# Selective state-space mixer followed by a routed mixture of experts

A Trainium2 kernel in raw Bass, and a series of changes to it. Each change is traced through the code, then its result is given.

The kernel projects and convolves the context, derives per-position step sizes, and runs a state-space scan over 4 batches, 4 channel tiles and 16 states, so `unit` numbers 64 units per batch. For each unit ScalarE writes a decay into `ps[j % 2]`, GpSimd writes `bu[:, j, :]`, and VectorE scans them into `ps[2 + j % 2]` and weighs the result into `prod[:, j, :]`, which TensorE sums in PSUM. For each batch TensorE spreads 32 rows that ScalarE copies into `bc`. A second half normalises the tokens, picks 4 of 16 experts, and accumulates 18 expert blocks into `x2n`. Engines are ordered only by counting semaphores, several of which are preloaded (`SCANS` = 4, `ROWS_USED` = 16, `PRODS_USED` = 4, `ROWS_FREE` = 2) so that the first uses of each buffer pass.

## The inputs

The reference program's inputs, by name, type and shape:

~~~text
x: float32 [4, 512, 512]
ctx_1024: float32 [4, 512, 256]
L0_xattn_in_proj_w: float32 [512, 256]
L0_xattn_conv_w: float32 [512, 1, 4]
L0_xattn_conv_b: float32 [512]
L0_xattn_x_proj_w: float32 [48, 512]
L0_xattn_dt_proj_w: float32 [512, 16]
L0_xattn_dt_proj_b: float32 [512]
L0_xattn_A_log: float32 [512, 16]
L0_xattn_D: float32 [512]
L0_ffn_gate_weight: float32 [16, 512]
L0_ffn_e_score_correction_bias: float32 [16]
L0_ffn_gate_w: float32 [16, 256, 512]
L0_ffn_up_w: float32 [16, 256, 512]
L0_ffn_down_w: float32 [16, 512, 256]
L0_ffn_sh_gate_w: float32 [512, 512]
L0_ffn_sh_up_w: float32 [512, 512]
L0_ffn_sh_down_w: float32 [512, 512]
~~~

## The kernel

This version passes the check below.

~~~python
from contextlib import ExitStack
import concourse.bass as bass
from concourse import mybir
F32 = mybir.dt.float32
BF16 = mybir.dt.bfloat16
ALU = mybir.AluOpType
ACT = mybir.ActivationFunctionType
AX = mybir.AxisListType
P = 128
NB, L, DM = 4, 512, 256
DI = 512
NT = DI // P
NS = 16
R = 16
NTAP = 4
XD = 3 * 2 * NS + R
E, K, NG, EG = 16, 4, 4, 4
F = 256
NW = E + 2
T = NB * L
TT = T // P
EPS = 1e-5
BIG = 3e38
SCALE = 2.5
WCOLS = NT * 2 * F + (F // P) * DI
def mixer_moe(nc, ctxT, xT, x, in_wT, conv_w, conv_b, xp_wT, dt_wT, dt_b, a_log, d_skip,
              router_wT, router_b, lower, upper, glower, gupper, ident_in, rowsel, experts, out):
    ctx = ExitStack()
    with ctx:
        def sb(name, shape, dt=F32):
            return ctx.enter_context(nc.sbuf_tensor(name, shape, dt))
        def sem(name):
            return ctx.enter_context(nc.semaphore(name))
        ident = sb("ident", [P, P])
        diag_d = sb("diag_d", [P, NT, P])
        sel = sb("sel", [96, 2 * NS, P], BF16)
        stack = sb("stack", [96, T], BF16)
        neg_a = sb("neg_a", [P, NT * NS])
        conv_w_s = sb("conv_w_s", [P, NT, NTAP])
        conv_b_s = sb("conv_b_s", [P, NT])
        dt_b_s = sb("dt_b_s", [P, NT])
        d_s = sb("d_s", [P, NT])
        mv = sb("mv", [P, TT, 2])
        st6 = sb("st6", [P, TT, 6])
        rstd = sb("rstd", [P, TT])
        nmr = sb("nmr", [P, TT])
        half = sb("half", [P, TT])
        sx = sb("sx", [P, NT, T])
        step = sb("step", [P, NT, T])
        u = sb("u", [P, NT, T])
        region = sb("region", [P, 2 * NS * L])
        ring = sb("ring", [P, 12 * L])
        lin = region[:, 0:NT * L].rearrange("p (t l) -> p t l", t=NT)
        en = region[:, 4 * L:8 * L].rearrange("p (t l) -> p t l", t=NT)
        wn = region[:, 8 * L:12 * L].rearrange("p (t l) -> p t l", t=NT)
        ln = region[:, 12 * L:16 * L].rearrange("p (t l) -> p t l", t=NT)
        ctx_s = region[:, 16 * L:24 * L].rearrange("p (c l) -> p c l", c=2)
        conv_acc = region[:, 24 * L:28 * L].rearrange("p (t l) -> p t l", t=NT)
        in_w_s = region[:, 28 * L:30 * L].rearrange("p (c e) -> p c e", c=2)
        PADL = L + NTAP
        padded = ring[:, 0:NT * PADL].rearrange("p (t l) -> p t l", t=NT)
        xp_w_s = ring[:, 2080:2080 + NT * XD].rearrange("p (t m) -> p t m", t=NT)
        xd = ring[:, 2560:2560 + L]
        resid = ring[:, 3072:3072 + L]
        dt_w_s = ring[:, 3584:3584 + DI]
        bc = region[:, :].rearrange("p (r l) -> p r l", r=2 * NS)
        bu = ring[:, 0:4 * L].rearrange("p (s l) -> p s l", s=4)
        prod = ring[:, 4 * L:8 * L].rearrange("p (s l) -> p s l", s=4)
        du = ring[:, 8 * L:10 * L].rearrange("p (s l) -> p s l", s=2)
        xt_s = ring[:, 10 * L:12 * L].rearrange("p (s l) -> p s l", s=2)
        x2n = u[:, :, :].rearrange("p t (a b) -> p (t a) b", b=DI)
        xnT = step[:, :, :].rearrange("p t (a b) -> p (t a) b", b=DI)
        xn = ring[:, 0:4 * DI].rearrange("p (s l) -> p s l", s=4)
        sg = ring[:, 4 * L:4 * L + 2 * F].rearrange("p (s f) -> p s f", s=2)
        hh = ring[:, 5 * L:5 * L + 2 * F].rearrange("p (s f) -> p s f", s=2)
        hT = ring[:, 6 * L:6 * L + 2 * F].rearrange("p (s f) -> p s f", s=2)
        rt_w = ring[:, 7 * L:7 * L + NT * E].rearrange("p (t e) -> p t e", t=NT)
        rt_b = ring[:, 7 * L + 64:7 * L + 64 + E]
        small = ring[:, 8 * L:12 * L].rearrange("p (s l) -> p s l", s=8)
        wbuf = region[:, 0:2 * WCOLS].rearrange("p (s c) -> p s c", s=2)
        cmp1 = region[:, 2 * WCOLS:2 * WCOLS + TT * E * E]
        cmp2 = region[:, 2 * WCOLS + TT * E * E:2 * WCOLS + 2 * TT * E * E]
        low_s = sb("low_s", [P, E, E])
        up_s = sb("up_s", [P, E, E])
        glow_s = sb("glow_s", [P, NG, NG])
        gup_s = sb("gup_s", [P, NG, NG])
        gate = sb("gate", [P, TT, NW])
        ps = [ctx.enter_context(nc.psum_tensor(f"bank{i}", [P, L], F32)) for i in range(8)]
        in_ctx, in_inw, in_conv, in_xp, in_dtw, in_a, in_ident, in_sel = (
            sem("in_" + n) for n in ("ctx", "inw", "conv", "xp", "dtw", "a", "ident", "sel"))
        in_x = [sem(f"in_x{b}") for b in range(NB)]
        in_router, in_masks = sem("in_router"), sem("in_masks")
        in_xt = [sem(f"in_xt{s}") for s in range(2)]
        in_w = [sem(f"in_w{s}") for s in range(2)]
        pad_zero, neg_a_done, a_exp, diag_done = sem("pad_zero"), sem("neg_a_done"), sem("a_exp"), sem("diag_done")
        xm_done, xm_copied, conv_step, u_done = sem("xm_done"), sem("xm_copied"), sem("conv_step"), sem("u_done")
        stat6, stats_done, var_eps, rstd_done, nmr_done, gate_done = (
            sem("stat6"), sem("stats_done"), sem("var_eps"), sem("rstd_done"), sem("nmr_done"), sem("gate_done"))
        xd_done, xd_copied, split_step = sem("xd_done"), sem("xd_copied"), sem("split_step")
        dtp_done, lin_copied = sem("dtp_done"), sem("lin_copied")
        en_in, en_done, ln_done, sp_step, step_done = (
            sem("en_in"), sem("en_done"), sem("ln_done"), sem("sp_step"), sem("step_done"))
        row_done, row_copied = sem("row_done"), sem("row_copied")
        da_done, bu_done, scan_done, prod_done, prod_used = (
            sem("da_done"), sem("bu_done"), sem("scan_done"), sem("prod_done"), sem("prod_used"))
        du_done, y_read, x2_done = sem("du_done"), sem("y_read"), sem("x2_done")
        t1_done, t1_copied, st6_c, mv_c, vareps_c, rstd_c = (
            sem("t1_done"), sem("t1_copied"), sem("st6_c"), sem("mv_c"), sem("vareps_c"), sem("rstd_c"))
        xn_done, t2_done, t2_copied, logit_done, exp_done, route = (
            sem("xn_done"), sem("t2_done"), sem("t2_copied"), sem("logit_done"), sem("exp_done"), sem("route"))
        gu_done, sg_done, h_done, ht_done, ht_copied, y_done, acc_done, out_done = (
            sem("gu_done"), sem("sg_done"), sem("h_done"), sem("ht_done"), sem("ht_copied"),
            sem("y_done"), sem("acc_done"), sem("out_done"))
        BANKS_A = NT
        SCANS, PRODS_USED, ROWS_FREE, ROWS_USED = 4, 4, 2, NS
        NSPLIT = 6
        HS, Y0 = 2, TT + 1
        def unit(b, dt, n):
            return b * (NT * NS) + (dt * NS + n)
        def bcols(b):
            return bass.ds(b * L, L)
        block = ctx.enter_context(nc.Block())
        @block.sync
        def _(sp):
            sp.dma_start(in_w_s, in_wT).then_inc(in_inw, 16)
            sp.dma_start(ctx_s, ctxT).then_inc(in_ctx, 16)
            for dst, src in ((conv_w_s, conv_w), (conv_b_s, conv_b), (dt_b_s, dt_b), (d_s, d_skip)):
                sp.dma_start(dst[:], src).then_inc(in_conv, 16)
            sp.dma_start(neg_a[:], a_log).then_inc(in_a, 16)
            for b in range(NB):
                sp.dma_start(sx[:, :, b * L:(b + 1) * L], x[b].rearrange("(t p) l -> p t l", p=P)).then_inc(in_x[b], 16)
            sp.dma_start(xp_w_s, xp_wT).then_inc(in_xp, 16)
            sp.dma_start(dt_w_s[96:96 + R, :], dt_wT).then_inc(in_dtw, 16)
            sp.dma_start(ident[:], ident_in).then_inc(in_ident, 16)
            sp.dma_start(sel[:], rowsel).then_inc(in_sel, 16)
            for dst, src in ((low_s, lower), (up_s, upper), (glow_s, glower), (gup_s, gupper)):
                sp.dma_start(dst[:], src).then_inc(in_masks, 16)
            sp.wait_ge(step_done, 1 + NB)
            with sp.Fori(0, NB) as b:
                for dt in range(NT):
                    sp.wait_ge(x2_done, b * NT + dt + 1)
                    sp.dma_start(xt_s[:, dt % 2, :], xT[:, dt, bcols(b)]).then_inc(in_xt[dt % 2], 16)
            sp.wait_ge(x2_done, 2 + NB * NT)
            sp.dma_start(rt_w, router_wT).then_inc(in_router, 16)
            sp.dma_start(rt_b, router_b).then_inc(in_router, 16)
            with sp.Fori(0, NW // 2) as pair:
                for s in range(2):
                    sp.wait_ge(y_done, Y0 + pair * (2 * TT) + (s - 1) * TT)
                    sp.dma_start(wbuf[:, s, :], experts[bass.ds(pair * 2 + s, 1), :, :].rearrange("a p c -> p (a c)"))\
                        .then_inc(in_w[s], 16)
            for t in range(TT):
                sp.wait_ge(acc_done, HS + (NW - 1) * TT + t + 1)
                sp.dma_start(out[t * P:(t + 1) * P, :], x2n[:, t, :]).then_inc(out_done, 16)
            sp.wait_ge(out_done, 16 * TT)
        @block.tensor
        def _(pe):
            pe.sem_inc(xm_copied, BANKS_A)
            pe.wait_ge(in_inw, 16)
            pe.wait_ge(in_ctx, 16)
            with pe.Fori(0, NB) as b:
                for dt in range(NT):
                    pe.wait_ge(xm_copied, b * NT + dt + 1)
                    for c in range(2):
                        mm = pe.matmul(ps[dt][:], in_w_s[:, c, dt * P:(dt + 1) * P], ctx_s[:, c, bcols(b)],
                                       start=c == 0, stop=c == 1)
                    mm.then_inc(xm_done, 1)
            pe.sem_inc(lin_copied, NT)
            pe.sem_inc(xd_copied, 1)
            pe.wait_ge(in_xp, 16)
            pe.wait_ge(in_dtw, 16)
            pe.wait_ge(u_done, NT + NB * NT)
            pe.wait_ge(xm_copied, BANKS_A + NB * NT)
            with pe.Fori(0, NB) as b:
                pe.wait_ge(xd_copied, b + 1)
                for dt in range(NT):
                    mm = pe.matmul(ps[4][0:XD, :], xp_w_s[:, dt, :], u[:, dt, bcols(b)], start=dt == 0, stop=dt == NT - 1)
                mm.then_inc(xd_done, 1)
                pe.wait_ge(xd_copied, b + 2)
                for dt in range(NT):
                    pe.wait_ge(lin_copied, b * NT + dt + 1)
                    pe.matmul(ps[dt][:], dt_w_s[96:96 + R, dt * P:(dt + 1) * P], xd[96:96 + R, :],
                              start=True, stop=True).then_inc(dtp_done, 1)
            pe.wait_ge(in_ident, 16)
            pe.wait_ge(in_sel, 16)
            pe.wait_ge(diag_done, NT)
            pe.wait_ge(lin_copied, NT + NB * NT)
            pe.wait_ge(split_step, 1 + NSPLIT * NB)
            pe.sem_inc(row_copied, ROWS_FREE)
            def spread(b, n):
                for k in range(2):
                    pe.wait_ge(row_copied, b * (2 * NS) + 2 * n + k + 1)
                    pe.matmul(ps[6 + k][:], sel[:, k * NS + n, :], stack[:, bcols(b)], start=True, stop=True)\
                        .then_inc(row_done, 1)
            def skip(b, dt):
                pe.wait_ge(y_read, b * NT + dt + 1)
                pe.matmul(ps[4 + dt % 2][:], diag_d[:, dt, :], u[:, dt, bcols(b)], start=True, stop=False,
                          skip_group_check=True)
            def add(b, dt, n, j, last=False):
                pe.wait_ge(prod_done, ROWS_USED + unit(b, dt, n) + 1)
                pe.matmul(ps[4 + dt % 2][:], ident[:], prod[:, j, :], start=False, stop=last,
                          skip_group_check=True).then_inc(prod_used, 1)
            with pe.Fori(0, NB) as b:
                lag = 4
                for n in range(NS):
                    spread(b, n)
                    if n == 0:
                        skip(b, 0)
                    if n >= lag:
                        add(b, 0, n - lag, (n - lag) % 4)
                for n in range(NS - lag, NS):
                    add(b, 0, n, n % 4)
                for dt in range(1, NT):
                    skip(b, dt)
                    with pe.Fori(0, NS // 4) as i:
                        for j in range(4):
                            add(b, dt, i * 4 + j, j)
            pe.wait_ge(x2_done, 2 + NB * NT)
            for t in range(TT):
                if t >= 4:
                    pe.wait_ge(t1_copied, t - 3)
                for c in range(NT):
                    mm = pe.transpose(ps[t % 4][:, c * P:(c + 1) * P], sx[:, c, t * P:(t + 1) * P], ident[:])
                mm.then_inc(t1_done, 1)
            pe.wait_ge(in_router, 32)
            pe.wait_ge(t1_copied, TT)
            def logits(t):
                pe.wait_ge(t2_copied, t + 1)
                for c in range(NT):
                    mm = pe.matmul(ps[0][:, t * E:(t + 1) * E], xnT[:, t, c * P:(c + 1) * P], rt_w[:, c, :],
                                   start=c == 0, stop=c == NT - 1)
                mm.then_inc(logit_done, 1)
            for t in range(TT):
                pe.wait_ge(xn_done, t + 1)
                if t >= 4:
                    pe.wait_ge(t2_copied, t - 3)
                for c in range(NT):
                    mm = pe.transpose(ps[4 + t % 4][:, c * P:(c + 1) * P], xn[:, t % 4, c * P:(c + 1) * P], ident[:])
                mm.then_inc(t2_done, 1)
                if t >= 1:
                    logits(t - 1)
            logits(TT - 1)
            pe.wait_ge(exp_done, 1)
            def up(pair, s, t):
                k = pair * (2 * TT) + s * TT + t
                if t == 0:
                    pe.wait_ge(in_w[s], pair * 16 + 16)
                pe.wait_ge(h_done, k + 1)
                for c in range(NT):
                    mm = pe.matmul(ps[t % 2][:], xnT[:, t, c * P:(c + 1) * P], wbuf[:, s, c * 2 * F:(c + 1) * 2 * F],
                                   start=c == 0, stop=c == NT - 1)
                mm.then_inc(gu_done, 1)
            def turn(pair, s, t):
                k = pair * (2 * TT) + s * TT + t
                pe.wait_ge(h_done, 2 + k + 1)
                pe.wait_ge(ht_copied, k + 1)
                for c in range(F // P):
                    mm = pe.transpose(ps[2 + t % 2][:, c * P:(c + 1) * P], hh[:, t % 2, c * P:(c + 1) * P], ident[:])
                mm.then_inc(ht_done, 1)
            def down(pair, s, t):
                k = pair * (2 * TT) + s * TT + t
                pe.wait_ge(ht_copied, 2 + k + 1)
                pe.wait_ge(acc_done, k + 1)
                for c in range(F // P):
                    o = NT * 2 * F + c * DI
                    mm = pe.matmul(ps[4 + t % 2][:], hT[:, t % 2, c * P:(c + 1) * P], wbuf[:, s, o:o + DI],
                                   start=c == 0, stop=c == F // P - 1)
                mm.then_inc(y_done, 1)
            for s in (h_done, ht_copied, acc_done, ht_done):
                pe.sem_inc(s, HS)
            pe.sem_inc(y_done, Y0)
            with pe.Fori(0, NW // 2) as pair:
                order = [(s, t) for s in range(2) for t in range(TT)]
                for i in range(len(order) + 2):
                    if i < len(order):
                        up(pair, *order[i])
                    if 1 <= i <= len(order):
                        turn(pair, *order[i - 1])
                    if i >= 2:
                        down(pair, *order[i - 2])
        @block.scalar
        def _(act):
            act.wait_ge(in_a, 16)
            act.activation(neg_a[:], neg_a[:], ACT.Exp).then_inc(a_exp, 1)
            act.wait_ge(in_conv, 64)
            with act.Fori(0, NB) as b:
                for dt in range(NT):
                    act.wait_ge(xm_done, b * NT + dt + 1)
                    act.wait_ge(conv_step, 1 + b * (NT * NTAP))
                    act.activation(padded[:, dt, NTAP - 1:NTAP - 1 + L], ps[dt][:], ACT.Copy).then_inc(xm_copied, 1)
                for dt in range(NT):
                    act.wait_ge(conv_step, 1 + b * (NT * NTAP) + NT * (NTAP - 1) + dt + 1)
                    act.wait_ge(in_conv, 64)
                    act.activation(u[:, dt, bcols(b)], conv_acc[:, dt, :], ACT.Silu, bias=conv_b_s[:, dt:dt + 1])\
                        .then_inc(u_done, 1)
            act.wait_ge(nmr_done, 1)
            with act.Fori(0, NB) as b:
                for dt in range(NT):
                    act.activation(sx[:, dt, bcols(b)], sx[:, dt, bcols(b)], ACT.Silu,
                                   bias=nmr[:, bass.ds(b * NT + dt, 1)], scale=rstd[:, bass.ds(b * NT + dt, 1)])\
                        .then_inc(gate_done, 1)
            with act.Fori(0, NB) as b:
                act.wait_ge(xd_done, b + 1)
                act.wait_ge(dtp_done, 1 + b * NT)
                act.wait_ge(split_step, 1 + b * NSPLIT)
                act.activation(xd[0:XD, :], ps[4][0:XD, :], ACT.Copy).then_inc(xd_copied, 1)
                act.wait_ge(step_done, 1 + b)
                for dt in range(NT):
                    act.wait_ge(dtp_done, 1 + b * NT + dt + 1)
                    act.activation(lin[:, dt, :], ps[dt][:], ACT.Identity, bias=dt_b_s[:, dt:dt + 1]).then_inc(lin_copied, 1)
                act.wait_ge(en_in, b + 1)
                act.activation(en, en, ACT.Exp).then_inc(en_done, 1)
                act.wait_ge(en_done, b + 1)
                act.activation(ln, en, ACT.Ln, bias=1.0).then_inc(ln_done, 1)
            act.wait_ge(neg_a_done, 1)
            act.wait_ge(step_done, 1 + NB)
            def decay(b, dt, n, j):
                if dt > 0:
                    act.wait_ge(scan_done, SCANS + unit(b, dt, n) - 1)
                act.activation(ps[j % 2][:], step[:, dt, bcols(b)], ACT.Exp,
                               scale=neg_a[:, bass.ds(n + dt * NS, 1)]).then_inc(da_done, 1)
            with act.Fori(0, NB) as b:
                for n in range(NS):
                    for k in range(2):
                        act.wait_ge(row_done, b * (2 * NS) + 2 * n + k + 1)
                        act.wait_ge((bu_done, prod_done)[k], unit(b, 0, n) + 1)
                        if k == 1:
                            act.wait_ge(scan_done, SCANS + unit(b, 0, n) - 1)
                        act.activation(bc[:, k * NS + n, :], ps[6 + k][:], ACT.Copy).then_inc(row_copied, 1)
                    decay(b, 0, n, n % 4)
                for dt in range(1, NT):
                    with act.Fori(0, NS // 4) as i:
                        for j in range(4):
                            decay(b, dt, i * 4 + j, j)
            for t in range(TT):
                act.wait_ge(t1_done, t + 1)
                act.activation(x2n[:, t, :], ps[t % 4][:], ACT.Copy).then_inc(t1_copied, 1)
            for t in range(TT):
                act.wait_ge(t2_done, t + 1)
                act.activation(xnT[:, t, :], ps[4 + t % 4][:], ACT.Copy).then_inc(t2_copied, 1)
            act.wait_ge(logit_done, TT)
            act.activation(small[:, 0, :], ps[0][:, 0:TT * E], ACT.Exp, scale=-1.0).then_inc(exp_done, 1)
            with act.Fori(0, NW // 2) as pair:
                def silu(s, t):
                    k = pair * (2 * TT) + s * TT + t
                    act.wait_ge(gu_done, k + 1)
                    act.wait_ge(h_done, k + 1)
                    act.activation(sg[:, t % 2, :], ps[t % 2][:, 0:F], ACT.Silu).then_inc(sg_done, 1)
                def turned(s, t):
                    k = pair * (2 * TT) + s * TT + t
                    act.wait_ge(ht_done, HS + k + 1)
                    act.wait_ge(y_done, Y0 + k - 1)
                    act.activation(hT[:, t % 2, :], ps[2 + t % 2][:, 0:F], ACT.Copy).then_inc(ht_copied, 1)
                order = [(s, t) for s in range(2) for t in range(TT)]
                for i in range(len(order) + 1):
                    if i < len(order):
                        silu(*order[i])
                    if i >= 1:
                        turned(*order[i - 1])
        @block.gpsimd
        def _(pool):
            pool.memset(half[:], -0.5).then_inc(var_eps, 1)
            pool.wait_ge(stats_done, TT)
            pool.tensor_scalar(rstd[:], mv[:, :, 1], 1.0, EPS, ALU.mult, ALU.add).then_inc(var_eps, 1)
            pool.wait_ge(var_eps, 2)
            pool.tensor_tensor(rstd[:], rstd[:], half[:], ALU.pow).then_inc(rstd_done, 1)
            pool.wait_ge(step_done, 1 + NB)
            pool.sem_inc(bu_done, ROWS_USED)
            def scaled(b, dt):
                pool.wait_ge(bu_done, ROWS_USED + unit(b, dt, 0))
                pool.tensor_tensor(du[:, dt % 2, :], step[:, dt, bcols(b)], u[:, dt, bcols(b)], ALU.mult)\
                    .then_inc(du_done, 1)
            def inject(b, dt, n, j):
                if j == 0:
                    pool.wait_ge(du_done, b * NT + dt + 1)
                if dt == 0:
                    pool.wait_ge(row_copied, ROWS_FREE + b * (2 * NS) + 2 * n + 1)
                pool.wait_ge(scan_done, unit(b, dt, n) + 1)
                pool.tensor_tensor(bu[:, j, :], du[:, dt % 2, :], bc[:, bass.ds(n, 1), :].rearrange("p a l -> p (a l)"),
                                   ALU.mult).then_inc(bu_done, 1)
            with pool.Fori(0, NB) as b:
                scaled(b, 0)
                for n in range(NS):
                    inject(b, 0, n, n % 4)
                for dt in range(1, NT):
                    scaled(b, dt)
                    with pool.Fori(0, NS // 4) as i:
                        for j in range(4):
                            inject(b, dt, i * 4 + j, j)
            pool.wait_ge(mv_c, TT)
            pool.tensor_scalar(rstd[:], mv[:, :, 1], 1.0, EPS, ALU.mult, ALU.add).then_inc(vareps_c, 1)
            pool.wait_ge(vareps_c, 1)
            pool.tensor_tensor(rstd[:], rstd[:], half[:], ALU.pow).then_inc(rstd_c, 1)
        @block.vector
        def _(dve):
            for dt in range(NT):
                last = dve.memset(padded[:, dt, 0:NTAP - 1], 0.0)
            last.then_inc(pad_zero, 1)
            dve.sem_inc(u_done, NT)
            for s in (conv_step, dtp_done, split_step, step_done):
                dve.sem_inc(s, 1)
            dve.wait_ge(in_conv, 64)
            dve.wait_ge(pad_zero, 1)
            with dve.Fori(0, NB) as b:
                for tap in range(NTAP):
                    for dt in range(NT):
                        o = NTAP - 1 - tap
                        w = conv_w_s[:, dt, o:o + 1]
                        if tap == 0:
                            dve.wait_ge(xm_copied, BANKS_A + b * NT + dt + 1)
                            dve.wait_ge(u_done, b * NT + dt + 1)
                            ins = dve.tensor_scalar(conv_acc[:, dt, :], padded[:, dt, o:o + L], w, None, ALU.mult)
                        else:
                            dve.wait_ge(conv_step, 1 + b * (NT * NTAP) + (tap - 1) * NT + dt + 1)
                            ins = dve.scalar_tensor_tensor(conv_acc[:, dt, :], padded[:, dt, o:o + L], w,
                                                           conv_acc[:, dt, :], ALU.mult, ALU.add)
                        ins.then_inc(conv_step, 1)
            for b in range(NB):
                dve.wait_ge(in_x[b], 16)
                for dt in range(NT):
                    dve.bn_stats(st6[:, b * NT + dt, :], sx[:, dt, b * L:(b + 1) * L]).then_inc(stat6, 1)
            for t in range(TT):
                dve.wait_ge(stat6, t + 1)
                dve.bn_aggr(mv[:, t, :], st6[:, t, :]).then_inc(stats_done, 1)
            dve.wait_ge(rstd_done, 1)
            dve.scalar_tensor_tensor(nmr[:], mv[:, :, 0], -1.0, rstd[:], ALU.mult, ALU.mult).then_inc(nmr_done, 1)
            dve.wait_ge(a_exp, 1)
            dve.tensor_scalar(neg_a[:], neg_a[:], -1.0, None, ALU.mult).then_inc(neg_a_done, 1)
            dve.wait_ge(in_ident, 16)
            for dt in range(NT):
                dve.tensor_scalar(diag_d[:, dt, :], ident[:], d_s[:, dt:dt + 1], None, ALU.mult).then_inc(diag_done, 1)
            with dve.Fori(0, NB) as b:
                dve.wait_ge(xd_copied, 1 + b + 1)
                n = [0]
                def split(ins):
                    n[0] += 1
                    ins.then_inc(split_step, 1)
                    dve.wait_ge(split_step, 1 + b * NSPLIT + n[0])
                split(dve.tensor_scalar(stack[:, bcols(b)], xd[0:96, :], 1.0, None, ALU.mult))
                split(dve.tensor_tensor(resid[0:96, :], xd[0:96, :], stack[:, bcols(b)], ALU.subtract))
                split(dve.tensor_scalar(stack[32:64, bcols(b)], resid[32:64, :], 1.0, None, ALU.mult))
                split(dve.tensor_scalar(stack[64:96, bcols(b)], resid[64:96, :], 1.0, None, ALU.mult))
                split(dve.tensor_tensor(resid[64:96, :], resid[64:96, :], stack[64:96, bcols(b)], ALU.subtract))
                split(dve.tensor_scalar(stack[64:96, bcols(b)], resid[64:96, :], 1.0, None, ALU.mult))
                dve.wait_ge(lin_copied, NT + b * NT + NT)
                dve.scalar_tensor_tensor(en, lin, -1.0, lin, ALU.mult, ALU.min).then_inc(en_in, 1)
                dve.wait_ge(en_done, b + 1)
                dve.tensor_scalar(wn, en, 1.0, 1.0, ALU.add, ALU.subtract).then_inc(sp_step, 1)
                dve.wait_ge(sp_step, b * 3 + 1)
                dve.tensor_tensor(wn, wn, en, ALU.subtract).then_inc(sp_step, 1)
                dve.wait_ge(ln_done, b + 1)
                dve.scalar_tensor_tensor(ln, lin, 0.0, ln, ALU.max, ALU.add).then_inc(sp_step, 1)
                dve.wait_ge(sp_step, b * 3 + 3)
                dve.tensor_tensor(step[:, :, bcols(b)], ln, wn, ALU.subtract).then_inc(step_done, 1)
            dve.sem_inc(scan_done, SCANS)
            dve.sem_inc(prod_done, ROWS_USED)
            dve.sem_inc(prod_used, PRODS_USED)
            dve.sem_inc(y_read, 2)
            dve.sem_inc(x2_done, 2)
            def scan(b, dt, n, j):
                dve.wait_ge(da_done, unit(b, dt, n) + 1)
                dve.wait_ge(bu_done, ROWS_USED + unit(b, dt, n) + 1)
                dve.wait_ge(prod_done, ROWS_USED + unit(b, dt, n) - 1)
                dve.tensor_tensor_scan(ps[2 + j % 2][:], ps[j % 2][:], bu[:, j, :], 0.0, ALU.mult, ALU.add)\
                    .then_inc(scan_done, 1)
            def weigh(b, dt, n, j):
                if dt == 0:
                    dve.wait_ge(row_copied, ROWS_FREE + b * (2 * NS) + 2 * n + 2)
                dve.wait_ge(scan_done, SCANS + unit(b, dt, n) + 1)
                dve.wait_ge(prod_used, unit(b, dt, n) + 1)
                dve.tensor_tensor(prod[:, j, :], ps[2 + j % 2][:],
                                  bc[:, bass.ds(n + NS, 1), :].rearrange("p a l -> p (a l)"), ALU.mult)\
                    .then_inc(prod_done, 1)
            def units(b, dt, n0):
                scan(b, dt, n0, 0)
                for j in range(1, 4):
                    scan(b, dt, n0 + j, j)
                    weigh(b, dt, n0 + j - 1, j - 1)
                weigh(b, dt, n0 + 3, 3)
            def finish(b, dt):
                dve.wait_ge(prod_used, PRODS_USED + unit(b, dt, NS))
                dve.tensor_tensor(sx[:, dt, bcols(b)], ps[4 + dt % 2][:], sx[:, dt, bcols(b)], ALU.mult).then_inc(y_read, 1)
                dve.wait_ge(y_read, 2 + b * NT + dt + 1)
                dve.wait_ge(in_xt[dt % 2], b * 32 + 16 * (dt // 2 + 1))
                dve.tensor_tensor(sx[:, dt, bcols(b)], sx[:, dt, bcols(b)], xt_s[:, dt % 2, :], ALU.add).then_inc(x2_done, 1)
            dve.wait_ge(gate_done, NB * NT)
            with dve.Fori(0, NB) as b:
                for i in range(NS // 4):
                    units(b, 0, 4 * i)
                for dt in range(1, NT):
                    units(b, dt, 0)
                    finish(b, dt - 1)
                    with dve.Fori(1, NS // 4) as i:
                        units(b, dt, i * 4)
                finish(b, NT - 1)
            for t in range(TT):
                dve.wait_ge(t1_copied, t + 1)
                dve.bn_stats(st6[:, t, :], x2n[:, t, :]).then_inc(st6_c, 1)
                if t >= 1:
                    dve.wait_ge(st6_c, t)
                    dve.bn_aggr(mv[:, t - 1, :], st6[:, t - 1, :]).then_inc(mv_c, 1)
            dve.wait_ge(st6_c, TT)
            dve.bn_aggr(mv[:, TT - 1, :], st6[:, TT - 1, :]).then_inc(mv_c, 1)
            dve.wait_ge(rstd_c, 1)
            for t in range(TT):
                if t >= 4:
                    dve.wait_ge(t2_done, t - 3)
                dve.tensor_scalar(xn[:, t % 4, :], x2n[:, t, :], mv[:, t, 0:1], rstd[:, t:t + 1],
                                  ALU.subtract, ALU.mult).then_inc(xn_done, 1)
            dve.wait_ge(in_masks, 64)
            dve.wait_ge(in_router, 32)
            dve.wait_ge(exp_done, 1)
            n = [0]
            def then(ins):
                n[0] += 1
                ins.then_inc(route, 1)
                dve.wait_ge(route, n[0])
            def tokens(i):
                return small[:, i, :].rearrange("p (t e) -> p t e", t=TT)
            score, choice, pairmax, pairmin, gsum, gsel = (tokens(i) for i in (0, 1, 2, 3, 4, 5))
            then(dve.tensor_scalar(score, score, 1.0, None, ALU.add))
            then(dve.reciprocal(score, score))
            then(dve.tensor_tensor(choice, score, rt_b.unsqueeze(1).to_broadcast([P, TT, E]), ALU.add))
            pairs = small[:, 1, :].rearrange("p (q two) -> p q two", two=2)
            pmax, pmin = small[:, 2, 0:TT * E // 2], small[:, 3, 0:TT * E // 2]
            then(dve.tensor_tensor(pmax, pairs[:, :, 0], pairs[:, :, 1], ALU.max))
            then(dve.tensor_tensor(pmin, pairs[:, :, 0], pairs[:, :, 1], ALU.min))
            a = pmax.rearrange("p (g two) -> p g two", two=2)
            c = pmin.rearrange("p (g two) -> p g two", two=2)
            G = TT * NG
            g1, g2, g3 = small[:, 4, 0:G], small[:, 4, G:2 * G], small[:, 4, 2 * G:3 * G]
            then(dve.tensor_tensor(g1, a[:, :, 0], a[:, :, 1], ALU.max))
            then(dve.tensor_tensor(g2, a[:, :, 0], a[:, :, 1], ALU.min))
            then(dve.tensor_tensor(g3, c[:, :, 0], c[:, :, 1], ALU.max))
            then(dve.tensor_tensor(g2, g2, g3, ALU.max))
            then(dve.tensor_tensor(g1, g1, g2, ALU.add))
            def rank(value, width, low, up):
                other = value.unsqueeze(2).to_broadcast([P, TT, width, width])
                own = value.unsqueeze(3).to_broadcast([P, TT, width, width])
                size = TT * width * width
                p1 = cmp1[:, 0:size].rearrange("p (t i j) -> p t i j", t=TT, i=width)
                p2 = cmp2[:, 0:size].rearrange("p (t i j) -> p t i j", t=TT, i=width)
                lowb = low[:].unsqueeze(1).to_broadcast([P, TT, width, width])
                upb = up[:].unsqueeze(1).to_broadcast([P, TT, width, width])
                then(dve.tensor_tensor(p1, other, own, ALU.is_ge))
                then(dve.tensor_tensor(p2, other, own, ALU.is_gt))
                then(dve.tensor_tensor(p1, p1, lowb, ALU.mult))
                then(dve.tensor_tensor(p2, p2, upb, ALU.mult))
                then(dve.tensor_tensor(p1, p1, p2, ALU.add))
                return p1
            r = rank(g1.rearrange("p (t g) -> p t g", t=TT), NG, glow_s, gup_s)
            gr = small[:, 5, 0:G]
            then(dve.tensor_reduce(gr.rearrange("p (t g) -> p t g", t=TT), r, AX.X, ALU.add))
            then(dve.tensor_scalar(gr, gr, 2.0, None, ALU.is_lt))
            pen = small[:, 5, G:2 * G]
            then(dve.tensor_scalar(pen, gr, BIG, BIG, ALU.mult, ALU.subtract))
            ch4 = small[:, 1, :].rearrange("p (g k) -> p g k", k=EG)
            then(dve.tensor_tensor(ch4, ch4, gr.unsqueeze(2).to_broadcast([P, G, EG]), ALU.mult))
            then(dve.tensor_tensor(ch4, ch4, pen.unsqueeze(2).to_broadcast([P, G, EG]), ALU.add))
            r = rank(choice, E, low_s, up_s)
            chosen = tokens(2)
            then(dve.tensor_reduce(chosen, r, AX.X, ALU.add))
            then(dve.tensor_scalar(chosen, chosen, float(K), None, ALU.is_lt))
            then(dve.tensor_tensor(chosen, chosen, score, ALU.mult))
            tot = small[:, 3, 0:TT]
            then(dve.tensor_reduce(tot, chosen, AX.X, ALU.add))
            then(dve.tensor_scalar(tot, tot, 1e-20, None, ALU.add))
            then(dve.reciprocal(tot, tot))
            then(dve.tensor_tensor(chosen, chosen, tot.unsqueeze(2).to_broadcast([P, TT, E]), ALU.mult))
            then(dve.memset(gate[:, :, E:NW], 1.0))
            then(dve.tensor_scalar(gate[:, :, 0:E], chosen, SCALE, None, ALU.mult))
            with dve.Fori(0, NW // 2) as pair:
                def gated(s, t):
                    k = pair * (2 * TT) + s * TT + t
                    dve.wait_ge(sg_done, k + 1)
                    dve.wait_ge(ht_done, k + 1)
                    dve.scalar_tensor_tensor(hh[:, t % 2, :], sg[:, t % 2, :],
                                             gate[:, t, bass.ds(pair * 2 + s, 1)], ps[t % 2][:, F:2 * F],
                                             ALU.mult, ALU.mult).then_inc(h_done, 1)
                def add_up(s, t):
                    k = pair * (2 * TT) + s * TT + t
                    dve.wait_ge(y_done, Y0 + k + 1)
                    dve.tensor_tensor(x2n[:, t, :], x2n[:, t, :], ps[4 + t % 2][:], ALU.add).then_inc(acc_done, 1)
                order = [(s, t) for s in range(2) for t in range(TT)]
                for i in range(len(order) + 2):
                    if i < len(order):
                        gated(*order[i])
                    if i >= 2:
                        add_up(*order[i - 2])
def kernel(**inputs):
    import numpy as np
    import concourse.bacc as bacc
    from concourse.bass_utils import run_bass_kernel_spmd
    a = {k: np.asarray(v) for k, v in inputs.items()}
    def lhs(w):
        return w.T.reshape(-1, P, w.shape[0]).transpose(1, 0, 2)
    def col(v):
        return v.reshape(NT, P, *v.shape[1:]).swapaxes(0, 1)
    xp = a["L0_xattn_x_proj_w"]
    bc_rows = xp[R:]
    sg_, su_, sd_ = a["L0_ffn_sh_gate_w"], a["L0_ffn_sh_up_w"], a["L0_ffn_sh_down_w"]
    gw = np.concatenate([a["L0_ffn_gate_w"], sg_.reshape(2, F, DI)])
    uw = np.concatenate([a["L0_ffn_up_w"], su_.reshape(2, F, DI)])
    dw = np.concatenate([a["L0_ffn_down_w"], sd_.reshape(DI, 2, F).transpose(1, 0, 2)])
    w1 = np.concatenate([gw, uw], axis=1).transpose(0, 2, 1).reshape(NW, NT, P, 2 * F).transpose(0, 2, 1, 3)
    w2 = dw.transpose(0, 2, 1).reshape(NW, F // P, P, DI).transpose(0, 2, 1, 3)
    experts = np.concatenate([w1.reshape(NW, P, -1), w2.reshape(NW, P, -1)], axis=2)
    low = np.tril(np.ones((E, E), np.float32), -1)
    glow = low[:NG, :NG]
    rowsel = np.zeros((96, 2 * NS, P), np.float32)
    for part in range(3):
        for r in range(2 * NS):
            rowsel[32 * part + r, r] = 1.0
    def wide(m):
        return np.broadcast_to(m, (P, *m.shape))
    arrays = {
        "ctxT": a["ctx_1024"].reshape(T, 2, P).transpose(2, 1, 0),
        "xT": a["x"].reshape(T, NT, P).transpose(2, 1, 0),
        "x": a["x"],
        "in_wT": lhs(a["L0_xattn_in_proj_w"]),
        "conv_w": col(a["L0_xattn_conv_w"][:, 0]),
        "conv_b": col(a["L0_xattn_conv_b"]),
        "xp_wT": lhs(np.concatenate([bc_rows, bc_rows, bc_rows, xp[:R]])),
        "dt_wT": a["L0_xattn_dt_proj_w"].T,
        "dt_b": col(a["L0_xattn_dt_proj_b"]),
        "a_log": col(a["L0_xattn_A_log"]).reshape(P, NT * NS),
        "d_skip": col(a["L0_xattn_D"]),
        "router_wT": lhs(a["L0_ffn_gate_weight"]),
        "router_b": wide(a["L0_ffn_e_score_correction_bias"]),
        "lower": wide(low), "upper": wide(low.T), "glower": wide(glow), "gupper": wide(glow.T),
        "ident_in": np.eye(P, dtype=np.float32),
        "rowsel": rowsel.astype(mybir.dt.np(BF16)),
        "experts": experts,
    }
    arrays = {k: np.ascontiguousarray(v) for k, v in arrays.items()}
    nc = bacc.Bacc("TRN2", target_bir_lowering=False, num_devices=1)
    args = [nc.dram_tensor(k, v.shape, mybir.dt.from_np(v.dtype), kind="ExternalInput").ap() for k, v in arrays.items()]
    out = nc.dram_tensor("out", (T, DI), F32, kind="ExternalOutput").ap()
    mixer_moe(nc, *args, out)
    got = run_bass_kernel_spmd(nc, [arrays], core_ids=[0]).results[0]["out"]
    return got.reshape(a["x"].shape)
~~~

## The check

Each version is built for the chip and then run in the instruction-level simulator with its race detector on. The run must end, and the outputs must be finite and agree with the reference within bounds. A version can fail by a data race (a PSUM bank conflict among them), a semaphore race, a deadlock, NaN or inf, wrong values, a read of memory that it has not written, or a refusal by the build. The simulator fills memory that was never written with NaN and refuses most reads of bytes that still belong to an earlier tile.

## Change 1, to the kernel above

~~~diff
--- before.py
+++ after.py
@@ -314,8 +314,8 @@
             act.wait_ge(neg_a_done, 1)
             act.wait_ge(step_done, 1 + NB)
             def decay(b, dt, n, j):
-                if dt > 0:
-                    act.wait_ge(scan_done, SCANS + unit(b, dt, n) - 1)
+                act.wait_ge(step_done, 1 + NB)
+                act.wait_ge(scan_done, SCANS + unit(b, dt, n) - 1)
                 act.activation(ps[j % 2][:], step[:, dt, bcols(b)], ACT.Exp,
                                scale=neg_a[:, bass.ds(n + dt * NS, 1)]).then_inc(da_done, 1)
             with act.Fori(0, NB) as b:
@@ -323,8 +323,6 @@
                     for k in range(2):
                         act.wait_ge(row_done, b * (2 * NS) + 2 * n + k + 1)
                         act.wait_ge((bu_done, prod_done)[k], unit(b, 0, n) + 1)
-                        if k == 1:
-                            act.wait_ge(scan_done, SCANS + unit(b, 0, n) - 1)
                         act.activation(bc[:, k * NS + n, :], ps[6 + k][:], ACT.Copy).then_inc(row_copied, 1)
                     decay(b, 0, n, n % 4)
                 for dt in range(1, NT):
@@ -369,9 +367,9 @@
                 pool.wait_ge(bu_done, ROWS_USED + unit(b, dt, 0))
                 pool.tensor_tensor(du[:, dt % 2, :], step[:, dt, bcols(b)], u[:, dt, bcols(b)], ALU.mult)\
                     .then_inc(du_done, 1)
+                pool.wait_ge(step_done, 1 + NB)
+                pool.wait_ge(du_done, b * NT + dt + 1)
             def inject(b, dt, n, j):
-                if j == 0:
-                    pool.wait_ge(du_done, b * NT + dt + 1)
                 if dt == 0:
                     pool.wait_ge(row_copied, ROWS_FREE + b * (2 * NS) + 2 * n + 1)
                 pool.wait_ge(scan_done, unit(b, dt, n) + 1)
@@ -459,7 +457,6 @@
             def scan(b, dt, n, j):
                 dve.wait_ge(da_done, unit(b, dt, n) + 1)
                 dve.wait_ge(bu_done, ROWS_USED + unit(b, dt, n) + 1)
-                dve.wait_ge(prod_done, ROWS_USED + unit(b, dt, n) - 1)
                 dve.tensor_tensor_scan(ps[2 + j % 2][:], ps[j % 2][:], bu[:, j, :], 0.0, ALU.mult, ALU.add)\
                     .then_inc(scan_done, 1)
             def weigh(b, dt, n, j):
~~~

The change makes every decay wait on step_done and scan_done, drops the k == 1 scan_done wait, waits on du_done and step_done once after each scaled multiply, and removes scan's prod_done wait. Two things are to be checked: whether each scan writes ps[2 + j % 2] only after the weigh of two units earlier has read it, and whether every inject reads a finished du slot.

In `units`, VectorE issues the scans of units 0 and 1, the weigh of unit 0, then the scan of unit 2. That weigh reads bank 2 (`ps[2 + j % 2]` with j = 0), and the scan of unit 2 writes bank 2. The scan now waits for da_done at 3 and bu_done at 16 + 3 = 19. Its decay waited for scan_done at 4 + 2 - 1 = 5, which proves the scan of unit 0. Its inject needs scan_done at 3, below the preload of 4. The row copies wait for prod_done at no more than 3, below the preload of 16. Nothing proves the weigh. The Trainium skill's page "VectorE: DVE Perf Modes" calls the flush between ops no data-visibility fence, so issue order does not stand in for the semaphore.

Each `scaled` adds one to du_done and then waits for `b * NT + dt + 1`, exactly its own multiply. All 16 injects of that dt stand behind the wait, so every du read is of a finished slot. The write of bank 2 by the third scan still races with the weigh's read.

Verdict: it fails with a data race.

Result: the version failed with a data race.

~~~text
RaceCondition: Single-core race (core 0)
WRITE(bank2) without proper synchronization with prior op READ(bank2) which is DVE instruction #153, but this WRITE is only synchronized with DVE instructions through #151.
Prior Instruction I-3132 : DVE TensorTensor wait:S[prod_used]>=R[DVE_tmp_3109] out=[dt.float32@ring_set+2048:[[6144, 128], [1, 512]]] in=[dt.float32@bank2_set:[[512, 128], [1, 512]], dt.float32@region_set+8192:[[16384, 128], [1, 512]]] op=AluOpType.mult  update:S[prod_done]++1
[cut]
~~~

## Change 2, to the kernel above

~~~diff
--- before.py
+++ after.py
@@ -314,8 +314,8 @@
             act.wait_ge(neg_a_done, 1)
             act.wait_ge(step_done, 1 + NB)
             def decay(b, dt, n, j):
-                if dt > 0:
-                    act.wait_ge(scan_done, SCANS + unit(b, dt, n) - 1)
+                act.wait_ge(scan_done, SCANS + unit(b, dt, n) - 1)
+                act.wait_ge(step_done, 1 + NB)
                 act.activation(ps[j % 2][:], step[:, dt, bcols(b)], ACT.Exp,
                                scale=neg_a[:, bass.ds(n + dt * NS, 1)]).then_inc(da_done, 1)
             with act.Fori(0, NB) as b:
@@ -323,8 +323,6 @@
                     for k in range(2):
                         act.wait_ge(row_done, b * (2 * NS) + 2 * n + k + 1)
                         act.wait_ge((bu_done, prod_done)[k], unit(b, 0, n) + 1)
-                        if k == 1:
-                            act.wait_ge(scan_done, SCANS + unit(b, 0, n) - 1)
                         act.activation(bc[:, k * NS + n, :], ps[6 + k][:], ACT.Copy).then_inc(row_copied, 1)
                     decay(b, 0, n, n % 4)
                 for dt in range(1, NT):
~~~

The change moves the scan_done wait for dt == 0 from the k == 1 row copy into decay, which now waits on scan_done and then step_done for every dt. Two things are to be checked: whether each decay overwrites ps[j % 2] only after the scan of two units earlier has read it, and whether the k == 1 copy overwrites a bc row only after its last weigh.

The decay of unit U writes `ps[j % 2]`, last read by the scan of unit U - 2, since 16 states per tile keep j and U equal in parity. Its line `act.wait_ge(scan_done, SCANS + unit(b, dt, n) - 1)` asks for U + 3. Four counts are the preload, so U - 1 scans are complete, units 0 to U - 2. Units 0 and 1 ask for 3 and 4 and need only the preload. The step_done wait behind it asks for 5, one preload plus four batches, already passed before the loop. So every decay follows the needed scan, for dt == 0 as for later dt.

The k == 1 copy writes row `NS + n`, whose last reader in the previous batch is the weigh of dt = 3, state n, which is unit 64b + n - 16. The copy waits for prod_done at 64b + n + 1. With 16 preloaded, 64b + n - 15 weighs are complete, units 0 to 64b + n - 16. In batch 0 the threshold is at most 16 and passes. The row is free without any scan_done wait.

Verdict: it passes the check.

Result: the version passed the check.

## Change 3, on top of change 2

~~~diff
--- before.py
+++ after.py
@@ -323,6 +323,8 @@
                     for k in range(2):
                         act.wait_ge(row_done, b * (2 * NS) + 2 * n + k + 1)
                         act.wait_ge((bu_done, prod_done)[k], unit(b, 0, n) + 1)
+                        if k == 1:
+                            act.wait_ge(scan_done, SCANS + unit(b, 0, n) - 1)
                         act.activation(bc[:, k * NS + n, :], ps[6 + k][:], ACT.Copy).then_inc(row_copied, 1)
                     decay(b, 0, n, n % 4)
                 for dt in range(1, NT):
@@ -367,9 +369,9 @@
                 pool.wait_ge(bu_done, ROWS_USED + unit(b, dt, 0))
                 pool.tensor_tensor(du[:, dt % 2, :], step[:, dt, bcols(b)], u[:, dt, bcols(b)], ALU.mult)\
                     .then_inc(du_done, 1)
+                pool.wait_ge(du_done, b * NT + dt + 1)
+                pool.wait_ge(step_done, 1 + NB)
             def inject(b, dt, n, j):
-                if j == 0:
-                    pool.wait_ge(du_done, b * NT + dt + 1)
                 if dt == 0:
                     pool.wait_ge(row_copied, ROWS_FREE + b * (2 * NS) + 2 * n + 1)
                 pool.wait_ge(scan_done, unit(b, dt, n) + 1)
@@ -457,7 +459,6 @@
             def scan(b, dt, n, j):
                 dve.wait_ge(da_done, unit(b, dt, n) + 1)
                 dve.wait_ge(bu_done, ROWS_USED + unit(b, dt, n) + 1)
-                dve.wait_ge(prod_done, ROWS_USED + unit(b, dt, n) - 1)
                 dve.tensor_tensor_scan(ps[2 + j % 2][:], ps[j % 2][:], bu[:, j, :], 0.0, ALU.mult, ALU.add)\
                     .then_inc(scan_done, 1)
             def weigh(b, dt, n, j):
~~~

The change restores the k == 1 scan_done wait, moves the du_done wait from inject to the end of scaled beside a step_done wait, and deletes scan's prod_done wait. Two things are to be checked: whether du[:, dt % 2, :] is complete before every inject that reads it, and whether ps[2 + j % 2] has been read by its earlier weigh before scan writes it again.

Each `scaled` call writes `du[:, dt % 2, :]` and adds one to du_done. The call for (b, dt) is number b * 4 + dt counted from 0, and the next line waits for `b * NT + dt + 1`, a count that this call's own multiply completes. The step_done threshold of 5 was met before the loops. All 16 injects of that dt come after both waits in GpSimd's stream, so the du slot is complete for each of them.

For bank 2, VectorE's stream runs scan 0, scan 1, weigh 0, scan 2. Weigh 0 reads bank 2 and raises prod_done; scan 2 writes bank 2. Scan 2 waits for da_done at 3, whose decay needed scan_done at 5, thus scan 0 behind the 4 preloaded counts. It also waits for bu_done at 19, whose inject needed scan_done at 3. The restored k == 1 wait again names only scan 0, and the prod_done wait beside it asks for 3 against a preload of 16. No wait reaches weigh 0, and its earlier issue does not prove it complete. Scan 2 therefore overwrites bank 2 with the read of weigh 0 unordered.

Verdict: it fails with a data race.

Result: the version failed with a data race.

~~~text
RaceCondition: Single-core race (core 0)
WRITE(bank2) without proper synchronization with prior op READ(bank2) which is DVE instruction #153, but this WRITE is only synchronized with DVE instructions through #151.
Prior Instruction I-3148 : DVE TensorTensor wait:S[prod_used]>=R[DVE_tmp_3125] out=[dt.float32@ring_set+2048:[[6144, 128], [1, 512]]] in=[dt.float32@bank2_set:[[512, 128], [1, 512]], dt.float32@region_set+8192:[[16384, 128], [1, 512]]] op=AluOpType.mult  update:S[prod_done]++1
[cut]
~~~

## Change 4, to the kernel above

~~~diff
--- before.py
+++ after.py
@@ -323,8 +323,6 @@
                     for k in range(2):
                         act.wait_ge(row_done, b * (2 * NS) + 2 * n + k + 1)
                         act.wait_ge((bu_done, prod_done)[k], unit(b, 0, n) + 1)
-                        if k == 1:
-                            act.wait_ge(scan_done, SCANS + unit(b, 0, n) - 1)
                         act.activation(bc[:, k * NS + n, :], ps[6 + k][:], ACT.Copy).then_inc(row_copied, 1)
                     decay(b, 0, n, n % 4)
                 for dt in range(1, NT):
~~~

The change removes the scan_done wait that preceded the k == 1 row copy, leaving decay without a scan_done wait of its own when dt == 0. Two things are to be checked: whether the remaining prod_done wait orders each dt == 0 decay after the scan that last read ps[j % 2], and whether each bc row is overwritten only after its last reader in the previous batch.

The decay of unit 2 writes bank 0, which the scan of unit 0 reads. For dt == 0 the test `if dt > 0:` skips decay's own wait. Before that decay ScalarE waits for row_done at 6, bu_done at 3 and prod_done at 3. The last two are preloaded with 16, so they pass with no inject or weigh done. Row_done at 6 comes from TensorE's spread of state 2, which follows row_copied, raised by ScalarE itself. TensorE's first `add`, which does wait for a weigh, is issued only at n = 4. Nothing orders this decay after the scan of unit 0. The Trainium skill's PSUM page says that two engines on one bank and quadrant at once collide and that the hardware does not arbitrate.

The copies wait for bu_done or prod_done at `unit(b, 0, n) + 1`. Less the 16 preloaded, that proves the inject or weigh of unit 64b + n - 16, which is dt = 3, state n of the previous batch, the row's last reader. The rows hold, but bank 0 is written while the first scan may still read it.

Verdict: it fails with a data race.

Result: the version failed with a data race.

~~~text
PsumBankConflict: PSUM bank conflict (core 0): Activation WRITE(bank0) and the earlier DVE READ(bank0) both use PSUM bank 0, partitions 0-31, and nothing orders them: the earlier instruction is DVE instruction #151 and engine Activation is only synchronized with DVE instructions through #150. Two engines may not access one 2048-byte PSUM bank within the same 32-partition quadrant at the same time, reads included and whether or not their bytes overlap (here partitions 0-127 on DVE and 0-127 on Activation): the bank is one single-ported RAM per partition and the hardware does not arbitrate. On trn2 the NEFF runs to completion and NRT reports TRAINIUM_NC_ERROR_TYPE_PSUM_COLLISION (NRT_EXEC_COMPLETED_WITH_ERR, code 1004), a colliding read can return corrupted data and a colliding Activation or DVE write is mostly dropped; measured for every pairing of a PE write, an Activation read or write and a DVE read or write in one block, clean across quadrants and across banks. Order the two with a semaphore wait, or put them on different banks. (neuron-cc's scheduler fences such pairs, in a pass concourse does not run; Tile serializes the accesses to each PSUM bank.)
[cut]
~~~

## Change 5, to the kernel above

~~~diff
--- before.py
+++ after.py
@@ -369,9 +369,9 @@
                 pool.wait_ge(bu_done, ROWS_USED + unit(b, dt, 0))
                 pool.tensor_tensor(du[:, dt % 2, :], step[:, dt, bcols(b)], u[:, dt, bcols(b)], ALU.mult)\
                     .then_inc(du_done, 1)
+                pool.wait_ge(du_done, b * NT + dt + 1)
+                pool.wait_ge(step_done, 1 + NB)
             def inject(b, dt, n, j):
-                if j == 0:
-                    pool.wait_ge(du_done, b * NT + dt + 1)
                 if dt == 0:
                     pool.wait_ge(row_copied, ROWS_FREE + b * (2 * NS) + 2 * n + 1)
                 pool.wait_ge(scan_done, unit(b, dt, n) + 1)
~~~

The change moves gpsimd's du_done wait from inject at j == 0 to the end of scaled and adds a step_done wait there. Two things are to be checked: whether one du_done wait per scaled covers every inject in the inner Fori that reads that du slot, and whether the du_done and step_done thresholds are reached in every iteration without gpsimd's own later work.

`scaled` writes `du[:, dt % 2, :]` once per (b, dt), and its new last lines wait for du_done at `b * NT + dt + 1` and step_done at `1 + NB`. The 16 injects that read this slot follow in the same stream: unrolled for dt == 0, and four trips of four in the inner `pool.Fori(0, NS // 4)` for later dt. Semaphore counts never fall here and no other instruction writes the slot before the next `scaled` with that parity, two tiles on. One wait ahead of the inner loop thus covers every trip.

The multiply for (b, dt) is increment number b * 4 + dt + 1 of du_done, so the threshold is met by the instruction just issued. That multiply waits for bu_done at 16 + `unit(b, dt, 0)`: the 16 preloaded counts plus the injects already issued. Step_done has one preload and four increments from VectorE, 5 in all, and GpSimd passed the same threshold before its loops. Neither wait needs an inject that stands behind it, so each iteration proceeds and reads a finished slot.

Verdict: it passes the check.

Result: the version passed the check.
